# A change to a kernel

A Trainium2 kernel in raw Bass. Each change is traced through the code before it is run; then its result is given, and at the end why.

## The inputs

From the reference program:

~~~python
kernel_name = 'mk_prb_d2_jaxref_r8_1ff470'
~~~

The reference program's inputs, by name, type and shape:

~~~text
L0_attn_x: float32 [32, 256, 128]
L0_attn_Wq: float32 [128, 128]
L0_attn_bq: float32 [128]
L0_attn_Wk: float32 [128, 128]
L0_attn_bk: float32 [128]
L0_attn_Wv: float32 [128, 128]
L0_attn_bv: float32 [128]
L0_attn_Wo: float32 [128, 128]
L0_attn_bo: float32 [128]
L0_attn_g: float32 [16]
L0_attn_Wg1: float32 [64, 128]
L0_attn_bg1: float32 [64]
L0_attn_Wg2: float32 [16, 64]
L0_attn_bg2: float32 [16]
L0_ffn_Wr1: float32 [128, 32]
L0_ffn_br1: float32 [32]
L0_ffn_Wr2: float32 [32, 8]
L0_ffn_br2: float32 [8]
L0_ffn_Ws1: float32 [128, 512]
L0_ffn_bs1: float32 [512]
L0_ffn_Ws2: float32 [512, 128]
L0_ffn_bs2: float32 [128]
L0_ffn_We1: float32 [8, 128, 512]
L0_ffn_be1: float32 [8, 512]
L0_ffn_We2: float32 [8, 512, 128]
L0_ffn_be2: float32 [8, 128]
L1_attn_A_re: float32 [128, 64]
L1_attn_A_im: float32 [128, 64]
L1_attn_log_dt: float32 [128]
L1_attn_C_re: float32 [128, 64]
L1_attn_C_im: float32 [128, 64]
L1_attn_D: float32 [128]
L1_attn_W_out: float32 [128, 256]
L1_attn_b_out: float32 [256]
L1_attn_gamma: float32 [128]
L1_attn_beta: float32 [128]
L1_ffn_attn_nw: float32 [128]
L1_ffn_attn_nb: float32 [128]
L1_ffn_wg: float32 [128, 8]
L1_ffn_inter_w: float32 [8, 128, 512]
L1_ffn_inter_b: float32 [8, 512]
L1_ffn_output_w: float32 [8, 512, 128]
L1_ffn_output_b: float32 [8, 128]
L1_ffn_res_inter_w: float32 [128, 512]
L1_ffn_res_inter_b: float32 [512]
L1_ffn_res_output_w: float32 [512, 128]
L1_ffn_res_output_b: float32 [128]
L1_ffn_res_coef: float32 [128, 2]
~~~

## The kernel

This version passes the check below. Parts that the changes do not touch are left out, as marked.

~~~python
from contextlib import ExitStack, contextmanager
import numpy as np
import concourse.bass as bass
from concourse import mybir
F32 = mybir.dt.float32
F16 = mybir.dt.float16
ALU = mybir.AluOpType
ACT = mybir.ActivationFunctionType
AX = mybir.AxisListType
P = 128
B, T, D = 32, 256, 128
TOKENS = B * T
TILES = TOKENS // P
H, DK = 16, 8
HG = 64
E = 8
EA = E + 1
INTER = 512
KI = INTER // P
CAP = TOKENS // E
R1 = 32
NS = 64
GROUP = 4
GROUPS = TILES // GROUP
GN = GROUP * P
STACK = 4 * DK
VW = 32
PAIRS = H // 2
LOW = 16
CH = 8
LEAD = 3
KPAD = P + T
WCOLS = E + 2
LOT = 256
# ... lines 35 to 41 stand in the diff
P_OUT = P_BIAS + KI
PACK = P_OUT + D
ROW_ID, ROW_DW, ROW_W2, ROW_E1 = D, D + 1, D + 2, D + 3
ROW = D + 4
TINY = 1e-24
NEWTON = 3
ROOT_STEPS = 4 + 3 * NEWTON
EPS = 1e-5
EPS_NW = 1e-12
C_ID, C_TRI, C_JREV, C_LAG, C_MASK = 0, 128, 256, 264, 296
C_COUNT = C_MASK + 128
C_TOKEN = C_COUNT + 72
C_TABLE1 = C_TOKEN + 64
C_END = C_TABLE1 + 32
R_BQKV, R_BOUT, R_GAMMA, R_BETA = 0, 384, 640, 768
R_BO = 896
R_END = R_BO + D
class Chain:
    def __init__(self, engine, sem, first=0):
        self.engine, self.sem, self.first, self.n = engine, sem, first, 0
    def did(self, instruction):
        instruction.then_inc(self.sem, 1)
        self.n += 1
    def settle(self):
        self.engine.wait_ge(self.sem, self.first + self.n)
    def link(self, instruction):
        self.did(instruction)
        self.settle()
@contextmanager
def stage(nc, prefix, names):
    sems = {n: nc.alloc_semaphore(prefix + n) for n in names}
    with nc.Block() as block:
        yield sems, block
    nc.clear_and_free_semaphores(list(sems.values()))
    nc.all_engine_barrier()
def wait_from(engine, sem, value):
    if isinstance(value, int) and value <= 0:
        return
    engine.wait_ge(sem, value)
def staggered(engine, steps, count=GROUPS, buffers=2):
    peeled = 4
    for i in range(peeled):
        for step, lag in steps:
            if i >= lag:
                step(i - lag, (i - lag) % buffers)
    with engine.Fori(0, (count - peeled) // buffers) as r:
        for u in range(buffers):
            for step, lag in steps:
                step(r * buffers + (u + peeled - lag), (u - lag) % buffers)
    for i in range(count, count + max(lag for _, lag in steps)):
        for step, lag in steps:
            if i - lag < count:
                step(i - lag, (i - lag) % buffers)
def build(nc, a, out):
    with ExitStack() as ctx:
        def sb(name, shape, dt=F32):
            return ctx.enter_context(nc.sbuf_tensor(name, shape, dt))
        ps = ctx.enter_context(nc.psum_tensor("ps", [P, 8, 512], F32))
        stream = sb("stream", [P, TILES, D])
        xT = sb("xT", [P, TOKENS])
        cst = sb("cst", [P, C_END])
        rows = sb("rows", [P, R_END])
        ident16 = sb("ident16", [P, P], F16)
        weights = sb("weights", [P, TILES, WCOLS])
        power = sb("power", [P, 2 * GROUP])
        post = sb("post", [P, 1])
        ratio = sb("ratio", [P, TILES])
        pack0 = sb("pack0", [P, PACK])
        rowbuf = sb("rowbuf", [P, TILES, ROW])
        slots = sb("slots", [P, 2, TILES], mybir.dt.int32)
        table = sb("table", [P, LOTS[0]])
        table_int = sb("table_int", [P, LOTS[0]], mybir.dt.int32)
        slot_dram = [nc.dram_tensor(f"slots{i}", [(LOTS[i] * LOT + i * TOKENS), ROW], F32).ap() for i in range(2)]
        y_dram = [nc.dram_tensor(f"y{i}", [3 * TOKENS + LOTS[i] * LOT, D], F32).ap() for i in range(2)]
        kernel_dram = nc.dram_tensor("conv_kernel", [P, KPAD], F32).ap()
        ident = cst[:, C_ID:C_ID + P]
        m = dict(ps=ps, stream=stream, xT=xT, cst=cst, rows=rows, ident=ident, ident16=ident16,
                 weights=weights, power=power, post=post, kernel_dram=kernel_dram, rowbuf=rowbuf,
                 slots=slots, table=table, table_int=table_int, slot_dram=slot_dram, y_dram=y_dram,
                 xn=rowbuf[:, :, 0:D], ratio=ratio, pack0=pack0)
# ... lines 122 to 125 left out
        m["packs_loaded"] = ctx.enter_context(nc.semaphore("packs_loaded"))
# ... lines 127 to 130 left out
        m["packs"] = sb("packs", [P, E, PACK])
        m["y"] = m["packs"][:, :, :].rearrange("p e n -> p (e n)")[:, 0:TILES * D]
# ... lines 133 to 135 left out
        with ExitStack() as layer:
            m["toeplitz"] = layer.enter_context(nc.sbuf_tensor("toeplitz", [P, LEAD, CH, T], F32))
            shared0_and_gate1(nc, a, m)
            middle(nc, a, m, out)
def head(nc, a, m, out):
# ... lines 141 to 152 left out
    with ExitStack() as ctx:
        def sb(name, shape, dt=F32):
            return ctx.enter_context(nc.sbuf_tensor(name, shape, dt))
# ... lines 156 to 175 left out
        sem, block = ctx.enter_context(stage(nc, "k_",
            ("s4_loaded", "cst_loaded", "rows_loaded", "w_loaded", "dt", "args", "expo", "sine", "pair", "pick",
                "dcol", "turned_pair", "copied", "product", "product_out", "zeroed", "cleaned", "blank", "chain",
                "ones", "power", "moments", "rstd", "xn_ready", "turned", "xT_ready", "hidden_ready", "relu_ready",
                "gelu_done", "logits") + tuple(f"x{i}" for i in range(LOADS))))
# ... lines 181 to 192 left out
        def _(sp):
            sp.dma_start(s4[:, :], a["s4"]).then_inc(sem["s4_loaded"], 16)
            for i in range(LOADS):
                some = slice(i * per_load, (i + 1) * per_load)
                sp.dma_start(stream[:, some, :], a["x"].rearrange("(t p) d -> p t d", p=P)[:, some, :])\
# ... lines 198 to 205 left out
            for k in range(SPARE):
# ... lines 207 to 468 left out
def top2(nc, a, m):
    ps, cst = m["ps"], m["cst"]
    logits = ps[:, 4, :].rearrange("p (t e) -> p t e", e=E)
    with ExitStack() as ctx:
        def sb(name, shape, dt=F32):
            return ctx.enter_context(nc.sbuf_tensor(name, shape, dt))
# ... lines 475 to 482 left out
        before = sb("before2", [P, E, TILES])
        lots = sb("lots", [P, 4, E])
        reached = sb("reached", [P, LOTS[0], E])
        sem, block = ctx.enter_context(stage(nc, "t_",
            ("loaded", "args", "expo", "gate", "gated", "mask", "counts", "chain")))
# ... lines 488 to 508 left out
        def _(dve):
# ... lines 510 to 525 left out
            c.did(tt(m["rowbuf"][:, :, ROW_DW], v[3][:, :], v[2][:, :], ALU.subtract))
# ... lines 527 to 549 left out
def attention(nc, a, m):
# ... lines 551 to 553 left out
    with ExitStack() as ctx:
        def sb(name, shape, dt=F32):
            return ctx.enter_context(nc.sbuf_tensor(name, shape, dt))
# ... lines 557 to 567 left out
        on = sb("on", [P, 2, D])
        onT = sb("onT", [P, T])
        sem, block = ctx.enter_context(stage(nc, "a_",
            ("loaded", "v_zero", "v_ready", "qk_projected", "qk_ready", "v_projected", "v_taken", "squared", "summed",
                "norms", "normal", "highs", "stacked", "q_turned", "k_turned", "q_taken", "k_taken", "scores",
                "probs", "pv", "oT_ready", "out_turned", "rsum", "on_ready", "on_turned", "onT_ready", "mixed", "added",
                "scattered")))
# ... lines 575 to 579 left out
        def _(sp):
            sp.dma_start(wqkv[:, :], a["wqkv"]).then_inc(sem["loaded"], 16)
            sp.dma_start(wo[:, :], a["wo"]).then_inc(sem["loaded"], 16)
            sp.dma_start(m["packs"][:, :, :], a["experts0"][:, 0:E, :]).then_inc(m["packs_loaded"], 16)
# ... lines 584 to 729 left out
        def _(pool):
# ... lines 731 to 733 left out
            pool.wait_ge(m["cleared"], 16 * SPARE)
# ... lines 735 to 871 left out
def grouped(nc, a, m, layer):
# ... lines 873 to 876 left out
    with ExitStack() as ctx:
        def sb(name, shape, dt=F32):
            return ctx.enter_context(nc.sbuf_tensor(f"{name}_{layer}", shape, dt))
        packs = m["packs"]
# ... lines 881 to 889 left out
        sem, block = ctx.enter_context(stage(nc, f"r{layer}_",
            ["loaded", "own_ready", "turned", "x_ready", "upped", "hidden_ready", "downed",
                "first_ready", "picked", "weight_ready", "biased", "y_ready", "y_seen", "y_free"]
               + [f"rows{j}" for j in range(UNROLL)] + [f"sent{j}" for j in range(UNROLL)]))
# ... lines 894 to 907 left out
        def _(dve):
            def get_own(t, j):
                dve.wait_ge(sem["downed"], t + 1)
                e = dve.value_load(m["table_int"][0:1, bass.ds(t, 1)], min_val=0, max_val=E - 1)
                dve.tensor_copy(own[:, j, :], packs[:, bass.ds(e, 1), :].rearrange("p e n -> p (e n)"))\
# ... lines 913 to 920 left out
                dve.tensor_tensor(weight[:, j, :], first[:, j, :], rows[:, j, :, ROW_DW], ALU.mult)\
# ... lines 922 to 925 left out
            def take_x(t, j):
# ... lines 927 to 933 left out
                ins.then_inc(sem["x_ready"], 1)
            def put_y(t, j):
# ... lines 936 to 943 left out
                ins.then_inc(sem["y_ready"], 1)
            dve.sem_inc(sem["x_ready"], 2)
            dve.sem_inc(sem["y_ready"], 2)
            dve.sem_inc(sem["weight_ready"], UNROLL)
            dve.wait_ge(sem["loaded"], 16)
            dve.wait_ge(m["packs_loaded"], 16 * (layer + 1))
            staggered(dve, [(get_own, 0), (take_x, 0), (put_y, 2)], lots, UNROLL)
        @block.gpsimd
        def _(pool):
            pool.sem_inc(sem["y_free"], UNROLL)
            def send(t, j):
                pool.wait_ge(sem["y_ready"], t + 3)
                pool.sem_inc(sem["y_seen"], 1)
                for h in range(HALVES):
                    pool.indirect_dma_start(
                        m["y_dram"][layer], bass.IndirectOffsetOnAxis(ap=where[:, j, h:h + 1], axis=0),
                        y[:, j, h, :], None).then_inc(sem[f"sent{j}"], 16)
            def free(t, j):
                pool.wait_ge(sem[f"sent{j}"], t * (16 * HALVES // UNROLL)
# ... lines 963 to 966 left out
        def _(pe):
            pe.sem_inc(sem["downed"], UNROLL)
            pe.sem_inc(sem["upped"], 4)
            def turn(t, j):
                pe.wait_ge(sem[f"rows{j}"], rows_loaded(t, j))
                pe.wait_ge(sem["x_ready"], t + 1)
# ... lines 973 to 975 left out
            def make_hidden(t, j):
                pe.wait_ge(sem["x_ready"], t + 3)
# ... lines 978 to 984 left out
            def make_out(t, j):
                pe.wait_ge(sem["hidden_ready"], t + 3)
                pe.wait_ge(sem["y_ready"], t + 1)
# ... lines 988 to 1007 left out
def shared0_and_gate1(nc, a, m):
    ps, stream, xT, ident, z = m["ps"], m["stream"], m["xT"], m["ident"], m["xn"]
    pack = m["pack0"]
    BUFFERS = 2
    EARLY = 12
    with ExitStack() as ctx:
        def sb(name, shape, dt=F32):
            return ctx.enter_context(nc.sbuf_tensor(name, shape, dt))
# ... lines 1016 to 1024 left out
        sem, block = ctx.enter_context(stage(nc, "e0_",
            ("loaded", "upped", "hidden_ready", "downed", "bias_ready", "summed", "chain", "consumed",
                "raised", "roots", "xn_ready", "z_ready", "turned", "aT_ready", "logits", "kept")
            + tuple(f"routed{u}" for u in range(BUFFERS))))
# ... lines 1029 to 1044 left out
        def _(pool):
            def shift(g):
                pool.wait_ge(sem["kept"], g + 1)
                some = stream[:, tiles(g), :]
                pool.tensor_tensor(some, some, m["rows"][:, R_BETA:R_BETA + D].unsqueeze(1)
# ... lines 1050 to 1061 left out
        def _(pe):
            def make_hidden(g, ks):
                for k in ks:
                    if g:
                        pe.wait_ge(sem["hidden_ready"], (g - 1) * KI + k + 1)
                    pe.matmul(ps[:, k, :], pack[:, P * k:P * k + P], xT[:, columns(g)],
                              start=True, stop=True).then_inc(sem["upped"], 1)
            def make_out(g):
# ... lines 1070 to 1072 left out
                for t in range(GROUP):
                    for k in range(KI):
                        n = P_DOWN + D * k
                        ins = pe.matmul(ps[:, 4, P * t:P * t + P], hidden[:, g % 2, k, P * t:P * t + P],
                                        pack[:, n:n + D], start=(k == 0), stop=(k == KI - 1))
# ... lines 1078 to 1108 left out
        def _(act):
            def activate(g, ks):
                if g >= 2 and 0 in ks:
                    act.wait_ge(sem["downed"], g - 1)
                for k in ks:
                    act.wait_ge(sem["upped"], g * KI + k + 1)
                    act.activation(hidden[:, g % 2, k, :], ps[:, k, :], ACT.Silu,
                                   bias=pack[:, P_BIAS + k:P_BIAS + k + 1]).then_inc(sem["hidden_ready"], 1)
# ... lines 1117 to 1140 left out
        def _(dve):
# ... lines 1142 to 1153 left out
                for k in range(GROUP):
                    ins = ts(xn[:, u, k, :], stream[:, g * GROUP + k, :], mv[:, u, k, 0:1],
                             roots[:, u, 0, k:k + 1], ALU.subtract, ALU.mult)
                ins.then_inc(sem["xn_ready"], 1)
                tt(m["ratio"][:, tiles(g)], spread[:, u, 1, :], roots[:, u, 1, :], ALU.mult)
                dve.wait_ge(sem["xn_ready"], g + 1)
                tt(stream[:, tiles(g), :], stream[:, tiles(g), :], xn[:, u, :, :], ALU.add).then_inc(sem["kept"], 1)
            def take_logits(bank, first, end):
                dve.wait_ge(sem["logits"], end)
                dve.tensor_copy(m["weights"][:, first * GROUP:end * GROUP, 0:E + 2],
                                ps[:, bank, 0:(end - first) * GROUP * (E + 2)].rearrange("p (k e) -> p k e", e=E + 2))
            def add_and_measure(g):
                u = g % 2
                dve.wait_ge(sem["downed"], g + 1)
                tt(result[:, :, :], ps[:, 4, :].rearrange("p (k d) -> p k d", d=D),
                   out_bias[:, :].unsqueeze(1).broadcast_to([P, GROUP, D]), ALU.add).then_inc(sem["summed"], 1)
                dve.wait_ge(sem["summed"], g + 1)
                dve.wait_ge(sem["consumed"], g + 1)
                c.link(tt(stream[:, tiles(g), :], stream[:, tiles(g), :], result[:, :, :], ALU.add))
                for k in range(GROUP):
                    ins = dve.bn_stats(stats[:, k, :], stream[:, g * GROUP + k, :])
                c.link(ins)
                dve.memset(m["post"][:, :], 0.0)
                for k in range(GROUP):
                    ins = dve.bn_aggr(mv[:, u, k, :], stats[:, k, :])
                c.link(ins)
                raised, own = spread[:, u, 0, :], spread[:, u, 1, :]
                c.link(ts(raised, mv[:, u, :, 1], EPS, None, ALU.add))
                c.link(dve.reciprocal(own, raised))
                c.link(tt(own, own, mv[:, u, :, 1], ALU.mult))
                ts(own, own, EPS_NW, None, ALU.add).then_inc(sem["raised"], 1)
            dve.wait_ge(m["pack0_loaded"], 16)
            tt(out_bias[:, :], pack[:, P_OUT:PACK], m["rows"][:, R_BO:R_BO + D], ALU.add)\
                .then_inc(sem["bias_ready"], 1)
            dve.wait_ge(sem["bias_ready"], 1)
            add_routed(0)
            for g in range(GROUPS):
                add_and_measure(g)
                if g + 1 < GROUPS:
                    add_routed(g + 1)
                normalise(g)
            take_logits(7, 0, EARLY)
            take_logits(5, EARLY, GROUPS)
def tile_of(t, k):
    return t[:, bass.ds(k, 1), :].rearrange("p k d -> p (k d)")
def moments(dve, sem, g, source, first, stats, mv, rstd, post, eps):
    for k in range(GROUP):
        ins = dve.bn_stats(stats[:, k, :], tile_of(source, first + k))
    ins.then_inc(sem["stats"], 1)
    dve.wait_ge(sem["stats"], g + 1)
    dve.memset(post[:, :], 0.0)
    for k in range(GROUP):
        ins = dve.bn_aggr(mv[:, k, :], stats[:, k, :])
    ins.then_inc(sem["moments"], 1)
    dve.wait_ge(sem["moments"], g + 1)
    dve.tensor_scalar(rstd, mv[:, :, 1], eps, None, ALU.add).then_inc(sem["raised"], 1)
def inverse_roots(c, x, guess, root):
    dve, bits = c.engine, mybir.dt.int32
    c.link(dve.tensor_scalar(x[:, :], x[:, :], TINY, None, ALU.max))
    c.link(dve.tensor_scalar(guess[:, :].bitcast(bits), x[:, :].bitcast(bits), 1, None, ALU.logical_shift_right))
    c.did(dve.tensor_scalar(root[:, :].bitcast(bits), guess[:, :].bitcast(bits), -1.0, float(0x5f3759df),
                            ALU.mult, ALU.add))
    c.link(dve.tensor_scalar(x[:, :], x[:, :], -0.5, None, ALU.mult))
    for _ in range(NEWTON):
        c.link(dve.tensor_tensor(guess[:, :], root[:, :], root[:, :], ALU.mult))
        c.link(dve.tensor_tensor(guess[:, :], guess[:, :], x[:, :], ALU.mult))
        c.link(dve.scalar_tensor_tensor(root[:, :], guess[:, :], 1.5, root[:, :], ALU.add, ALU.mult))
def inverse_root(pool, sem, g, rstd, power):
    pool.wait_ge(sem["raised"], g + 1)
    pool.tensor_tensor(rstd, rstd, power[:, 0:GROUP], ALU.pow).then_inc(sem["rstd"], 1)
def load_toeplitz(sp, m, q):
    src = bass.AP(m["kernel_dram"].tensor, q * (CH * KPAD), [[1, P], [KPAD, CH], [1, T]])
    sp.dma_start(m["toeplitz"][:, q % LEAD, :, :], src).then_inc(m[f"toeplitz{q % LEAD}"], 16)
def middle(nc, a, m, out):
    ps, stream, xT, ident, rows, cst = m["ps"], m["stream"], m["xT"], m["ident"], m["rows"], m["cst"]
    weights, z0, toeplitz, pack = m["weights"], m["xn"], m["toeplitz"], m["pack0"]
    y = m["y"].rearrange("p (t h) -> p t h", h=D)
    CHUNKS, QUADS = D // CH, CH // 4
    SHARED_OUT = 3
    CONV, TURNED = (4, 5), (6, 7)
# ... lines 1234 to 1240 stand in the diff
        def sb(name, shape, dt=F32):
            return ctx.enter_context(nc.sbuf_tensor(name, shape, dt))
        hidden = sb("h1", [P, 2, KI, GN])
        result = sb("result1", [P, GROUP, D])
        xc = sb("xc", [P, 2, CH, 2, B])
        yb = sb("yb", [P, 2, QUADS, T])
        w_out = sb("w_out", [P, 2 * D])
        nwb = sb("nwb1", [P, 2])
        stats, mv = sb("stats2", [P, GROUP, 6]), sb("mv2", [P, 3, GROUP, 2])
        rstd, offset = sb("rstd2", [P, 3, GROUP]), sb("offset2", [P, 3, GROUP])
        zeros, place1 = sb("zeros4", [P, GROUP]), sb("place1", [P, GROUP])
        token = cst[:, C_TOKEN:C_TOKEN + TILES]
        late = toeplitz[:, :, :, :].rearrange("p b c t -> p (b c t)")
        glu = late[:, 0:3 * GROUP * 2 * D].rearrange("p (u k d) -> p u k d", u=3, d=2 * D)
        n = 3 * GROUP * 2 * D
        z = late[:, n:n + 3 * GN].rearrange("p (u k d) -> p u k d", u=3, d=D)
        yT = late[:, n + 3 * GN:n + 5 * GN].rearrange("p (u n) -> p u n", u=2)
        early = lambda i, e: m["y"][:, 512 * i:512 * i + 64 * e].rearrange("p (t e) -> p t e", e=e)
        gates, mask, place, slot = (early(i, E) for i in range(4))
        before = m["y"][:, 2048:2560].rearrange("p (e t) -> p e t", e=E)
        coef = early(5, 2)
        ones = m["y"][:, 3072:3072 + P]
        v = [m["y"][:, 3584 + 64 * i:3584 + 64 * i + 64] for i in range(4)]
        total = m["y"][:, 4096:4096 + E]
        rows1 = xT[:, 0:ROW_BUFFERS * GROUP * ROW].rearrange("p (u k d) -> p u k d", u=ROW_BUFFERS, d=ROW)
        n = ROW_BUFFERS * GROUP * ROW
        xs = xT[:, n:n + 2 * GN].rearrange("p (u n) -> p u n", u=2)
# ... lines 1268 to 1273 stand in the diff
            tuple(f"rows{j}" for j in range(ROW_BUFFERS)) + tuple(f"sent{j}" for j in range(SENDS)) +
            ("stored", "rows_turned", "x_ready", "y_biased", "y_ready", "loaded", "xc_ready", "convolved", "yb_ready", "turned", "placed",
                "upped", "hidden_ready", "downed", "summed", "evicted",
                "args", "expo", "mask", "counts", "chain", "slots", "zeros",
                "y_turned", "yT_ready", "projected", "biased", "tanh", "gated", "stats", "raised", "rstd", "offset",
                "normal", "scaled", "added", "scattered")))
        tiles = lambda g: slice(g * GROUP, g * GROUP + GROUP)
        @block.sync
        def _(sp):
            sp.dma_start(pack[:, :], a["experts1"][:, E, :]).then_inc(sem["loaded"], 16)
            sp.dma_start(w_out[:, :], a["w_out"]).then_inc(sem["loaded"], 16)
            sp.dma_start(nwb[:, :], a["nwb"]).then_inc(sem["loaded"], 16)
            for q in range(LEAD, CHUNKS):
                sp.wait_ge(sem["convolved"], q - LEAD + 1)
                load_toeplitz(sp, m, q)
            def store(g):
                sp.wait_ge(sem["added"], g + 1)
# ... lines 1291 to 1310 stand in the diff
        @block.gpsimd
        def _(pool):
            def take_chunk(q):
                if q >= 2:
                    pool.wait_ge(sem["convolved"], q - 1)
                for t in range(2):
                    ins = pool.tensor_tensor(
                        xc[:, q % 2, :, t, :], z0[:, t::2, q * CH:q * CH + CH].rearrange("p b c -> p c b"),
                        m["ratio"][:, t::2].unsqueeze(1).broadcast_to([P, CH, B]), ALU.mult)
                ins.then_inc(sem["xc_ready"], 1)
            def scatter(first, n):
                pool.wait_ge(sem["slots"], 1)
                for t in range(first, first + n):
                    scatter_tile(pool, m, 1, t, 0).then_inc(sem["scattered"], 16)
            def root(g):
                u = g % 3
                pool.wait_ge(sem["raised"], g + 1)
                pool.tensor_tensor(rstd[:, u, :], rstd[:, u, :], m["power"][:, 0:GROUP], ALU.pow)\
                    .then_inc(sem["rstd"], 1)
            def add(g):
                pool.wait_ge(sem["scaled"], g + 1)
                pool.wait_ge(sem["evicted"], g + 1)
                some = stream[:, tiles(g), :]
                pool.tensor_tensor(some, some, z[:, g % 3, :, :], ALU.add).then_inc(sem["added"], 1)
            take_chunk(0)
            take_chunk(1)
            for q in range(2, CHUNKS):
                take_chunk(q)
                if q >= CHUNKS - 12:
                    scatter(2 * (q - (CHUNKS - 12)), 2)
            done = 24
            for g in range(GROUPS + 3):
                if 1 <= g <= GROUPS:
                    root(g - 1)
                if g >= 3:
                    add(g - 3)
                if done < TILES:
                    scatter(done, 3)
                    done += 3
                    if done + 3 > TILES:
                        scatter(done, TILES - done)
                        done = TILES
            pool.wait_ge(sem["scattered"], 16 * TILES)
            pool.wait_ge(sem["stored"], 16 * GROUPS)
            for r in range(GROUPS):
                pool.wait_ge(sem["y_ready"], r + 1)
                for k in range(GROUP):
                    pool.indirect_dma_start(
# ... lines 1359 to 1365 stand in the diff
                pe.wait_ge(m[f"toeplitz{q % LEAD}"], 16 * (q // LEAD + 1))
                pe.wait_ge(sem["xc_ready"], q + 1)
                if q >= 2:
                    pe.wait_ge(sem["yb_ready"], q - 1)
                for k in range(QUADS):
                    bank = ps[:, CONV[q % 2], k * T:k * T + T]
                    for r in range(4):
                        pe.matmul(bank[32 * r:32 * r + 32, :], xc[:, q % 2, 4 * k + r, 0, :],
                                  toeplitz[:, q % LEAD, 4 * k + r, :], start=True, stop=False,
                                  tile_position=(0, 32 * r), skip_group_check=True)
                    for r in range(4):
                        ins = pe.matmul(bank[32 * r:32 * r + 32, 0:P], xc[:, q % 2, 4 * k + r, 1, :],
                                        toeplitz[:, q % LEAD, 4 * k + r, P:T], start=False, stop=True,
                                        tile_position=(0, 32 * r), skip_group_check=True)
                ins.then_inc(sem["convolved"], 1)
            def turn(q):
                pe.wait_ge(sem["yb_ready"], q + 1)
                if q < 2:
                    pe.wait_ge(sem["slots"], 1)
                else:
                    pe.wait_ge(sem["placed"], q - 1)
                for t in range(2):
                    for k in range(QUADS):
                        first = (t * QUADS + k) * P
                        ins = pe.transpose(ps[:, TURNED[q % 2], first:first + P], yb[:, q % 2, k, P * t:P * t + P],
                                           ident)
                ins.then_inc(sem["turned"], 1)
            def make_hidden(g):
                r = g - GROUPS
                if g == 0:
                    pe.wait_ge(sem["loaded"], 48)
                if r >= 0:
                    pe.wait_ge(sem["x_ready"], r + 1)
                    pe.wait_ge(m["packs_loaded"], 16 + 16 * (r // PER + 1))
                    own, x = m["packs"][:, r // PER, :], xs[:, r % 2, :]
                else:
                    own, x = pack, xT[:, g * GN:g * GN + GN]
                for k in range(KI):
                    n = g * KI + k
                    if n >= 3:
                        pe.wait_ge(sem["hidden_ready"], n - 2)
                    pe.matmul(ps[:, n % 3, :], own[:, P * k:P * k + P], x,
                              start=True, stop=True).then_inc(sem["upped"], 1)
            def make_out(g):
                own = m["packs"][:, (g - GROUPS) // PER, :] if g >= GROUPS else pack
                pe.wait_ge(sem["hidden_ready"], (g + 1) * KI)
                if g:
                    pe.wait_ge(sem["summed"], g)
                for t in range(GROUP):
                    for k in range(KI):
                        n = P_DOWN + D * k
                        ins = pe.matmul(ps[:, SHARED_OUT, P * t:P * t + P], hidden[:, g % 2, k, P * t:P * t + P],
                                        own[:, n:n + D], start=(k == 0), stop=(k == KI - 1))
                ins.then_inc(sem["downed"], 1)
            def turn_rows(r):
                pe.wait_ge(sem[f"rows{r % ROW_BUFFERS}"], 16 * (r // ROW_BUFFERS + 1))
                if r < 2:
                    pe.wait_ge(sem["biased"], GROUPS)
                else:
                    pe.wait_ge(sem["x_ready"], r - 1)
                for k in range(GROUP):
                    ins = pe.transpose(ps[:, ROW_TURN[r % 2], P * k:P * k + P],
                                       rows1[:, r % ROW_BUFFERS, k, 0:D], ident)
                ins.then_inc(sem["rows_turned"], 1)
            def half(i):
                if i == 0:
                    make_hidden(0)
                elif i == 2 * ALL - 1:
                    make_out(ALL - 1)
                elif i % 2:
                    make_hidden((i + 1) // 2)
                    if GROUPS <= (i + 1) // 2 + 1 < ALL:
                        turn_rows((i + 1) // 2 + 1 - GROUPS)
                else:
                    make_out(i // 2 - 1)
            def turn_y(g):
                if g == 0:
                    pe.wait_ge(sem["placed"], CHUNKS)
                if g >= 2:
                    pe.wait_ge(sem["yT_ready"], g - 1)
                for k in range(GROUP):
                    ins = pe.transpose(ps[:, GLU_TURN[g % 2], P * k:P * k + P], y[:, g * GROUP + k, :], ident)
                ins.then_inc(sem["y_turned"], 1)
            def project(g):
                pe.wait_ge(sem["yT_ready"], g + 1)
                if g:
                    pe.wait_ge(sem["biased"], g)
                for k in range(GROUP):
                    ins = pe.matmul(ps[:, GLU[k // 2], (k % 2) * 2 * D:(k % 2) * 2 * D + 2 * D],
                                    yT[:, g % 2, P * k:P * k + P], w_out[:, :], start=True, stop=True)
                ins.then_inc(sem["projected"], 1)
            convolve(0)
            half(0)
            count(pe, m, sem, mask, ones, COUNTS)
            half(1)
            convolve(1)
            half(2)
            for q in range(2, CHUNKS):
                turn(q - 2)
                convolve(q)
                if q % 2:
                    half(3 + q // 2 - 1)
            turn(CHUNKS - 2)
            half(10)
            turn(CHUNKS - 1)
            done = 11
            for g in range(GROUPS):
                turn_y(g)
                half(done)
                done += 1
                project(g)
                if g in (5, 11):
                    half(done)
                    done += 1
            for i in range(done, 2 * ALL):
                half(i)
        @block.scalar
        def _(act):
# ... lines 1484 to 1489 left out
            def activate(g):
                own = m["packs"][:, (g - GROUPS) // PER, :] if g >= GROUPS else pack
# ... lines 1492 to 1503 left out
            def take_yT(g):
                act.wait_ge(sem["y_turned"], g + 1)
# ... lines 1506 to 1538 left out
            done = 11
            for g in range(GROUPS):
                take_yT(g)
                if g >= 1:
                    gate(g - 1)
                half(done)
                done += 1
                if g >= 2:
                    normalise(g - 2)
                if g in (5, 11):
                    half(done)
                    done += 1
            half(done)
            gate(GROUPS - 1)
            normalise(GROUPS - 2)
            normalise(GROUPS - 1)
            for i in range(done + 1, 2 * ALL):
                half(i)
        @block.vector
        def _(dve):
            c = Chain(dve, sem["chain"])
            tt, ts, stt = dve.tensor_tensor, dve.tensor_scalar, dve.scalar_tensor_tensor
            wide = lambda t: t.unsqueeze(2).broadcast_to([P, TILES, E])
            def choose():
                jrev = cst[:, C_JREV:C_JREV + E].unsqueeze(1).broadcast_to([P, TILES, E])
                rowbuf = m["rowbuf"]
                c.did(dve.memset(ones, 1.0))
                softmax_parts(c, dve, (sem["expo"], 1), sem["args"], weights[:, :, 0:E], v[0], gates, v[1])
                softmax_parts(c, dve, (sem["expo"], 2), sem["args"], weights[:, :, E:E + 2], v[2], coef, v[3])
                first_of(c, dve, mask, gates, v[0], v[1], jrev)
                dve.engine_nop().then_inc(sem["mask"], 1)
                c.did(ts(rowbuf[:, :, ROW_E1], v[1], -1.0, float(E), ALU.mult, ALU.add))
                c.did(ts(rowbuf[:, :, ROW_ID], token, float(TOKENS), None, ALU.add))
                c.did(dve.memset(rowbuf[:, :, ROW_W2], 0.0))
                c.did(tt(gates, gates, mask, ALU.mult))
                dve.wait_ge(sem["counts"], 1)
                places(c, dve, ps, ones, before, place, total, COUNTS)
                c.link(tt(slot, mask, place, ALU.mult))
                c.link(dve.tensor_reduce(v[2], slot, AX.X, ALU.add))
                c.link(ts(v[3], v[2], float(CAP), None, ALU.is_lt))
                c.link(stt(v[2], rowbuf[:, :, ROW_E1], float(CAP), v[2], ALU.mult, ALU.add))
                c.link(tt(v[2], v[2], rowbuf[:, :, ROW_ID], ALU.subtract))
                c.link(tt(v[2], v[2], v[3], ALU.mult))
                c.link(tt(v[2], v[2], rowbuf[:, :, ROW_ID], ALU.add))
                c.did(dve.tensor_copy(m["slots"][:, 0, :], v[2]))
                c.did(dve.tensor_copy(m["table"][:, 0:LOTS[1]], cst[:, C_TABLE1:C_TABLE1 + LOTS[1]]))
                c.did(dve.tensor_copy(m["table_int"][:, 0:LOTS[1]], cst[:, C_TABLE1:C_TABLE1 + LOTS[1]]))
                c.link(ts(place, place, float(CAP), None, ALU.is_lt))
                c.link(tt(place, place, wide(coef[:, :, 1]), ALU.mult))
                c.link(tt(gates, gates, place, ALU.mult))
                c.did(dve.tensor_reduce(rowbuf[:, :, ROW_DW], gates, AX.X, ALU.add))
                c.link(dve.tensor_copy(weights[:, :, E], coef[:, :, 0]))
                dve.engine_nop().then_inc(sem["slots"], 1)
            def put_chunk(q):
                dve.wait_ge(sem["turned"], q + 1)
                for t in range(2):
                    half_bank = ps[:, TURNED[q % 2], t * CH * B:(t + 1) * CH * B]
                    ins = dve.tensor_copy(y[:, t::2, q * CH:q * CH + CH].rearrange("p b c -> p c b"),
                                          half_bank.rearrange("p (c b) -> p c b", b=B))
                ins.then_inc(sem["placed"], 1)
            def evict(g):
                dve.wait_ge(sem["downed"], g + 1)
                if g:
                    dve.wait_ge(sem["evicted"], g)
                tt(result[:, :, :], ps[:, SHARED_OUT, :].rearrange("p (k d) -> p k d", d=D),
                   pack[:, P_OUT:PACK].unsqueeze(1).broadcast_to([P, GROUP, D]), ALU.add).then_inc(sem["summed"], 1)
                dve.wait_ge(sem["summed"], g + 1)
                for k in range(GROUP):
                    t = g * GROUP + k
                    ins = stt(stream[:, t, :], result[:, k, :], weights[:, t, E:E + 1], stream[:, t, :],
                              ALU.mult, ALU.add)
                ins.then_inc(sem["evicted"], 1)
            def half(i):
                if i and i % 2 == 0:
                    evict(i // 2 - 1)
            def take_rows(r):
                dve.wait_ge(sem["rows_turned"], r + 1)
                if r >= 2:
                    dve.wait_ge(sem["upped"], (GROUPS + r - 1) * KI)
                if r >= SENDS:
# ... lines 1619 to 1624 stand in the diff
                    .then_inc(sem["x_ready"], 1)
            def put_y(r):
                dve.wait_ge(sem["downed"], GROUPS + r + 1)
                some = routed[:, r % SENDS, :, :]
                tt(some, ps[:, SHARED_OUT, :].rearrange("p (k d) -> p k d", d=D),
                   m["packs"][:, r // PER, P_OUT:PACK].unsqueeze(1).broadcast_to([P, GROUP, D]), ALU.add)\
                    .then_inc(sem["summed"], 1)
# ... lines 1632 to 1638 stand in the diff
                if g >= 3:
                    dve.wait_ge(sem["normal"], g - 2)
                tt(glu[:, g % 3, :, :], ps[:, GLU[0]:GLU[0] + 2, :].rearrange("p k (j d) -> p (k j) d", d=2 * D),
                   rows[:, R_BOUT:R_BOUT + 2 * D].unsqueeze(1).broadcast_to([P, GROUP, 2 * D]), ALU.add)\
                    .then_inc(sem["biased"], 1)
            def gate_and_measure(g):
                u = g % 3
                dve.wait_ge(sem["tanh"], g + 1)
                value = glu[:, u, :, 0:D]
                stt(value, glu[:, u, :, D:2 * D], 1.0, value, ALU.add, ALU.mult).then_inc(sem["gated"], 1)
                dve.wait_ge(sem["gated"], g + 1)
                for k in range(GROUP):
                    ins = dve.bn_stats(stats[:, k, :], glu[:, u, k, 0:D])
                c.link(ins)
                dve.memset(m["post"][:, :], 0.0)
                for k in range(GROUP):
                    ins = dve.bn_aggr(mv[:, u, k, :], stats[:, k, :])
                c.link(ins)
                ts(rstd[:, u, :], mv[:, u, :, 1], 4 * EPS, None, ALU.add).then_inc(sem["raised"], 1)
            def make_offset(g):
                u = g % 3
                dve.wait_ge(sem["rstd"], g + 1)
                c.link(tt(offset[:, u, :], mv[:, u, :, 0], rstd[:, u, :], ALU.mult))
                tt(offset[:, u, :], zeros[:, :], offset[:, u, :], ALU.subtract).then_inc(sem["offset"], 1)
            def scale(g):
                dve.wait_ge(sem["normal"], g + 1)
                tt(z[:, g % 3, :, :], z[:, g % 3, :, :],
                   rows[:, R_GAMMA:R_GAMMA + D].unsqueeze(1).broadcast_to([P, GROUP, D]), ALU.mult)\
                    .then_inc(sem["scaled"], 1)
            c.did(dve.memset(zeros[:, :], 0.0))
            choose()
            dve.wait_ge(sem["loaded"], 48)
            half(2)
            for q in range(2, CHUNKS):
                put_chunk(q - 2)
                if q % 2:
                    half(3 + q // 2 - 1)
            put_chunk(CHUNKS - 2)
            half(10)
            put_chunk(CHUNKS - 1)
            done = 11
            for g in range(GROUPS):
                if g >= 3:
                    scale(g - 3)
                if g >= 1:
                    gate_and_measure(g - 1)
                half(done)
                done += 1
                if g >= 1:
                    make_offset(g - 1)
                add_bias(g)
                if g in (5, 11):
                    half(done)
                    done += 1
            scale(GROUPS - 3)
            gate_and_measure(GROUPS - 1)
            make_offset(GROUPS - 1)
            take_rows(0)
            evict(GROUPS - 2)
            scale(GROUPS - 2)
            scale(GROUPS - 1)
            take_rows(1)
            evict(GROUPS - 1)
            for r in range(GROUPS):
                if r + 2 < GROUPS:
                    take_rows(r + 2)
                put_y(r)
def constants():
    c = np.zeros((P, C_END), np.float32)
    c[:, C_ID:C_ID + P] = np.eye(P)
    c[:, C_TRI:C_TRI + P] = np.triu(np.ones((P, P)), 1)
    c[:, C_JREV:C_JREV + E] = E - np.arange(E)
    down = np.arange(LOW)[::-1]
    c[:, C_LAG:C_LAG + 2 * LOW] = np.concatenate([down, LOW * down])
    c[:, C_COUNT:C_COUNT + LOTS[0]] = np.arange(LOTS[0])
    c[:, C_TOKEN:C_TOKEN + TILES] = np.arange(TILES) * P + np.arange(P)[:, None]
    c[:, C_TABLE1:C_TABLE1 + LOTS[1]] = np.arange(LOTS[1]) * LOT // CAP
    c[:, C_MASK:C_MASK + P] = np.kron(np.eye(8), np.ones((LOW, LOW)))
    return c
def arrange(i):
# ... lines 1719 to 1722 left out
    def pack(up, shared_up, down, shared_down, bias, shared_bias, out, shared_out):
# ... lines 1724 to 1728 left out
    r = {
# ... lines 1730 to 1743 left out
        "experts0": pack(*(f("L0_ffn_" + n) for n in ("We1", "Ws1", "We2", "Ws2", "be1", "bs1", "be2", "bs2"))),
# ... lines 1745 to 1747 left out
        "experts1": pack(*(f("L1_ffn_" + n) for n in ("inter_w", "res_inter_w", "output_w", "res_output_w",
# ... lines 1749 to 1752 left out
def kernel(**inputs):
# ... lines 1754 to 1758 left out
    out = nc.dram_tensor("out", (TOKENS + SPARE * BLANK * P, D), F32, kind="ExternalOutput").ap()
# ... lines 1760 to 1762 left out
~~~

## The check

Each version is built for the chip and then run in the instruction-level simulator with its race detector on. The run must end, and the outputs must be finite and agree with the reference within bounds. A version can fail by a data race, a semaphore race, a deadlock, NaN or inf, wrong values, a read of memory that it has not written, or a refusal by the build. The simulator fills memory that was never written with NaN and refuses most reads of bytes that still belong to an earlier tile. The race detector takes semaphore waits and drains, with what follows from them, as order. Queue order serves between TensorE's matmuls and transposes, except in the row-tile case below; on another engine it does not order a compute instruction's write after an earlier compute instruction's read, whatever the distance. It also counts as data races, when nothing orders them, two engines on one PSUM bank and 32-partition quadrant, reads included; two matmuls from different row tiles of one tiling mode into one bank and quadrant; and two Pool instructions in which different Q7 cores both read or both write the same 16 partitions, the cores being counted from each operand's start partition. A wait on an engine's compute instruction covers its earlier compute instructions. Most reads of SBUF or PSUM bytes last written under another tensor's name are refused, padding included.

## Change 1, to the kernel above

~~~diff
--- before.py
+++ after.py
@@ -35,7 +35,7 @@
 LOTS = (2 * TOKENS // LOT + E, TOKENS // LOT)
 UNROLL = 4
 BLANK = 8
-SPARE = 3
+SPARE = 4
 BLANK_CHUNKS = [(i, k) for i in range(2) for k in range(LOTS[i] * LOT // (BLANK * P))]
 P_DOWN = INTER
 P_BIAS = P_DOWN + KI * D
@@ -1234,7 +1234,7 @@
     GLU_TURN, GLU = (4, 7), (5, 6)
     COUNTS = (6, 7)
     ROW_TURN = (4, 5)
-    ROW_BUFFERS, SENDS = 3, 4
+    ROW_BUFFERS, SENDS = 3, 6
     ALL = 2 * GROUPS
     PER = GROUPS // E
     with ExitStack() as ctx:
@@ -1268,6 +1268,7 @@
         n += 2 * GN
         routed = xT[:, n:n + SENDS * GN].rearrange("p (u k d) -> p u k d", u=SENDS, d=D)
         where = sb("where1", [P, SENDS, GROUP], mybir.dt.int32)
+        share = sb("share1", [P, SENDS, GROUP])
         slots = m["slot_dram"][1][0:TOKENS, :].rearrange("(g p k) d -> g p (k d)", p=P, k=GROUP)
         final = out[0:TOKENS, :].rearrange("(t p) d -> p t d", p=P)
         sem, block = ctx.enter_context(stage(nc, "m_",
@@ -1291,20 +1292,23 @@
                 sp.dma_start(final[:, tiles(g), :], stream[:, tiles(g), :]).then_inc(sem["stored"], 16)
             def load_rows(r):
                 if r >= ROW_BUFFERS:
-                    sp.wait_ge(sem["y_ready"], r - ROW_BUFFERS + 1)
+                    sp.wait_ge(sem["x_ready"], r - ROW_BUFFERS + 1)
                 sp.dma_start(rows1[:, r % ROW_BUFFERS, :, :].rearrange("p k d -> p (k d)"), slots[r, :, :])\
                   .then_inc(sem[f"rows{r % ROW_BUFFERS}"], 16)
+            def load_pack(e):
+                sp.dma_start(m["packs"][:, e, :], a["experts1"][:, e, :]).then_inc(m["packs_loaded"], 16)
             for g in range(GROUPS - 6):
                 store(g)
-            sp.wait_ge(sem["y_turned"], GROUPS)
-            for e in range(E):
-                sp.dma_start(m["packs"][:, e, :], a["experts1"][:, e, :]).then_inc(m["packs_loaded"], 16)
             sp.wait_ge(sem["scattered"], 16 * TILES)
             sp.wait_ge(sem["upped"], GROUPS // 2 * KI)
             for r in range(ROW_BUFFERS):
                 load_rows(r)
+            sp.wait_ge(sem["y_turned"], GROUPS)
+            load_pack(0)
             for g in range(GROUPS - 6, GROUPS):
                 store(g)
+            for e in range(1, E):
+                load_pack(e)
             for r in range(ROW_BUFFERS, GROUPS):
                 load_rows(r)
             sp.wait_ge(sem["stored"], 16 * GROUPS)
@@ -1359,7 +1363,7 @@
                         out, bass.IndirectOffsetOnAxis(ap=where[:, r % SENDS, k:k + 1], axis=0),
                         routed[:, r % SENDS, k, :], None, compute_op=ALU.add).then_inc(sem[f"sent{r % SENDS}"], 16)
             for j in range(SENDS):
-                pool.wait_ge(sem[f"sent{j}"], 16 * GROUP * (GROUPS // SENDS))
+                pool.wait_ge(sem[f"sent{j}"], 16 * GROUP * len(range(j, GROUPS, SENDS)))
         @block.tensor
         def _(pe):
             def convolve(q):
@@ -1619,6 +1623,7 @@
                     dve.wait_ge(sem[f"sent{r % SENDS}"], 16 * GROUP * (r // SENDS))
                 some = rows1[:, r % ROW_BUFFERS, :, :]
                 area = float(BLANK * P * (r // 2 % SPARE))
+                dve.tensor_copy(share[:, r % SENDS, :], some[:, :, ROW_DW])
                 c.link(stt(place1[:, :], some[:, :, ROW_W2], -area, some[:, :, ROW_ID], ALU.mult, ALU.add))
                 ts(where[:, r % SENDS, :], place1[:, :], -float(TOKENS), None, ALU.add)
                 ts(xs[:, r % 2, :], ps[:, ROW_TURN[r % 2], :], nwb[:, 0:1], nwb[:, 1:2], ALU.mult, ALU.add)\
@@ -1632,7 +1637,7 @@
                 dve.wait_ge(sem["summed"], GROUPS + r + 1)
                 for k in range(GROUP):
                     ins = ts(routed[:, r % SENDS, k, :], routed[:, r % SENDS, k, :],
-                             rows1[:, r % ROW_BUFFERS, k, ROW_DW:ROW_DW + 1], None, ALU.mult)
+                             share[:, r % SENDS, k:k + 1], None, ALU.mult)
                 ins.then_inc(sem["y_ready"], 1)
             def add_bias(g):
                 dve.wait_ge(sem["projected"], g + 1)
~~~

### Trace

1. The hunks in order.
- `SPARE` 3 -> 4: size of `out`, the clear loop, the wait on `cleared`, and `area`.
- `SENDS` 4 -> 6: `routed`, `where`, the `sent{j}` semaphores.
- New tile `share` [P, 6, 4] F32.
- SP: `load_rows` waits on `x_ready` instead of `y_ready`. Loads of rows 0..2 move ahead of `y_turned`; pack 0 precedes stores 10..15; packs 1..7 follow them.
- Pool: the closing waits use `len(range(j, GROUPS, SENDS))`.
- DVE `take_rows`: copies `ROW_DW` into `share`.
- DVE `put_y`: takes its scalar from `share`.

2. `SPARE`. `out` has 8192 + 4·1024 = 12288 rows. `area` is 1024·(r//2 % 4), at most 3072, and each area has 1024 rows, so the four areas fit exactly. The clear is `for k in range(SPARE)` and the wait is `16 * SPARE`. The loop body is left out; both printed counts use the same name, so 64 is expected where 48 was.

3. Can two accumulating sends meet on a blank row? An area returns for the same parity after 8 groups. `take_rows(r + 2)` precedes `put_y(r)`, and for r+2 >= 6 it waits for the sends of r-4. Send r waits `y_ready` r+1, so groups r-4 and older have landed for r up to 13, and groups 9 and older for r=14 and r=15. Distances 7 and 8 are closed. Neighbours r and r+1 share an area as before; their blank ids are set in lines left out, and neither parity nor chunking of them was edited. The Trainium skill's DMA page warns that an accumulate beside another access of the same bytes loses data; stores to real rows are closed by `pool.wait_ge(sem["stored"], 16 * GROUPS)`.

4. `SENDS` and the space in `xT`. rows1 is 3·4·132 = 1584 floats, xs ends at 2608, and routed takes 6·512 = 3072, ending at 5680 of 8192. Routed now covers columns of shared groups up to 11. Can `put_y(0)` overwrite xT that PE still reads? It waits `downed` >= 17, issued by `make_out(16)`, after all `make_hidden(g)` for g < 16. Closed. For r=0..5 routed slots are fresh; r=6 waits `sent0` >= 64, r=12 waits 128, r=15 waits `sent3` >= 128 (groups 3 and 9). Each `sent{j}` has only one group in flight, because the next one needs that wait first, so a full sum is what is waited for.

5. Closing waits on Pool: j=0..3 have 3 groups each (192), j=4,5 have 2 (128); total 16 groups. The formula agrees with the increments of 4·16 per group. The old form would have given 2 for j=0; the new one does not.

6. `share` operands. The copy reads rows1 at stride 132, [P,4] F32 in SBUF, and writes [P,4]; legal on DVE. `share[:, r % SENDS, k:k + 1]` is a [P,1] F32 pointer scalar, legal. Who writes it before the read? `take_rows(r)` does, and the next line is `c.link(stt(...))`, whose wait covers the earlier copy. The Trainium skill's VectorE page says a pointer scalar read without a wait is stale; here the link stands between.

7. Write of `share` after the earlier read: take_rows(6) writes slot 0, which put_y(0) read. DVE queue order does not count. `dve.wait_ge(sem[f"sent{r % SENDS}"], ...)` stands before the copy. `sent0` reaches 64 only after Pool waited `y_ready` >= 1, and that increment is on the last `ts` of put_y(0). Ordered. `where` slot 0 has the same guard, and the sends reading it have finished.

8. `load_rows(r)` with `x_ready`. r=3 waits `x_ready` >= 1, r=15 waits 13. Readers of buffer 0 before load 3: PE `turn_rows(0)`, the share copy, and the stt. Is any later reader left? `put_y` now reads `share` only. The increment is on the `ts` to xs, behind the copy and the linked stt, and DVE waited `rows_turned` >= 1 for the transposes. Closed. `rows{j}` never has two loads in flight, because load 3 needs x_ready 1, which needs PE to have waited rows0 >= 16.

9. Rows 0..2 now load before `y_turned`. Destination: xT columns 0..1583, shared groups 0..3. `sp.wait_ge(sem["upped"], GROUPS // 2 * KI)` is 32, so groups 0..7 are done; closed without `y_turned`. Source: `scattered` >= 1024 is the sum of all 64 scatters, so all slots have landed.

10. Packs lie over `m["y"]` (8192 of 9248 floats). Pack 0 and all later ones still follow `sp.wait_ge(sem["y_turned"], GROUPS)`, the last PE transpose of y. The early temporaries there (gates, coef, ones, v) end before `slots`, which PE waited for in `turn(0)`. No pack starts earlier than this.

11. `packs_loaded`: make_hidden for r waits 16 + 16·(r//2 + 1): 32 for r=0,1, 48 for r=2. Several pack loads share this semaphore. On the chip the Trainium skill warns that such counts may mix. Could that be a new semaphore race? Packs 0..7 were already issued back to back with the same waits and no completion wait between, and still come in order 0..7 on SP; the edit only puts stores between pack 0 and the rest, so it adds no new pair of loads in flight. For r=0 the wait for 32 can be met only by loads already in the old set.

12. Deadlock with the new SP order. Does anything before stores 10..15 need those stores? `scattered`: Pool scatters 24 tiles in the convolution and 3 per trip, reaching 64 at g=12, with add(9) in the same trip. Stores 0..9 need only `added` 10. `upped` 32 and `y_turned` 16 come from PE and need none of those stores. Closed.
 - store(15) needs added 16, hence evict(15), which stands after take_rows(1) on DVE. That needs `turn_rows(1)`, issued at i=31 after `make_hidden(16)`, which waits pack 0 (32) and x_ready 1. Pack 0 is issued before the stores, and rows 0,1 too. make_out(15) at i=32 needs summed 15 from evict(14), which follows take_rows(0) only.
 - So had pack 0 followed the stores there would be a cycle; it does not.

13. Pack 1 follows store(15). Until then PE needs make_hidden(17) (r=1, pack 0), then at i=35 make_hidden(18) waits 48. evict(15) needs only make_out(15) at i=32, earlier on PE. Closed. turn_rows(2), at i=33, uses rows2, already loaded. load_rows(3) comes after the packs and waits x_ready 1; turn_rows(3) at i=35 waits for it after pack 1. No cycle.

14. Sends against stores: Pool starts sends after stored 256. take_rows(6), in trip r=4, waits `sent0` 64, needing only put_y(0) and the stores. Stores do not need take_rows(6). Closed; SP load 6 waits x_ready 4, available.

15. Space and semaphores. `where` grows 32 bytes and `share` adds 96; small growth, and the full total cannot be formed with allocations left out. The middle stage now has about 46 semaphores, of the 256 on the core, of which some are reserved.

16. Weighing. No fault was found. The riskiest new access is the reload of rows1 after `x_ready`; the copy into `share` ahead of the linked stt, with put_y reading only `share`, closes it. The tightest order is pack 0 before stores 10..15, closed by `load_pack(0)` standing first. What remains is the clear loop in lines left out. The forecast is that it passes.

Verdict before the run: it passes the check (chance of passing: 86 in 100).

### Result

The version failed with a semaphore race.

~~~text
SemaphoreRace: PE (I-12718) waits for semaphore $106 packs_loaded >= 48, which can be met by SP (I-11074) (incremented it to 48) and also by SP (I-11080) (incremented it to 144): on hardware the wait may pass after either.
~~~

## Trying a fix

PE's wait for 48 is `make_hidden(18)`, r=2: 16 from `experts0`, 16 each from packs 0 and 1. SP's increment to 48 is pack 1's, that to 144 pack 7's. `load_pack(1)` to `load_pack(7)` are issued with no wait between; engines finish apart, so later packs' increments can fill the count before pack 1 has landed. Previously rows 0..2 were queued behind every pack, so `x_ready` likely placed all packs before this wait; moving `load_rows` ahead removed that, and step 11 missed it. The wait must count every load in flight. Asking for 144 from r=2 does so and keeps the new SP order. The wait for 32 may stay: pack 1 follows store(15), hence evict(15), `make_out(15)` and PE's first wait for 32.

~~~diff
--- before.py
+++ after.py
@@ -1401,5 +1401,5 @@
                 if r >= 0:
                     pe.wait_ge(sem["x_ready"], r + 1)
-                    pe.wait_ge(m["packs_loaded"], 16 + 16 * (r // PER + 1))
+                    pe.wait_ge(m["packs_loaded"], 16 + 16 * (E if r >= PER else 1))
                     own, x = m["packs"][:, r // PER, :], xs[:, r % 2, :]
                 else:
~~~

From r=2 the wait asks for 16 + 16·8 = 144, the whole total, so no uncounted increment remains; r=0 and r=1 still ask for 32, which pack 0 alone supplies. SP issues packs 1 to 7 after store(15) without any further wait on PE, so no cycle arises. No space or semaphore is added. The remaining risk is a second fault among the reordered loads or sends; the traced guards there hold. Chance of passing: 88 in 100.

The patched version passed the check.

The run confirms that asking for 144 from r=2 removes the refusal; nothing was run on a chip. It cures the fault but adds more order than needed: group 18, which needs only pack 1, now waits for packs 2 to 7 as well, so that overlap is given up. "The wait must count every load in flight" is too strong: a semaphore per pack would also do. "which pack 0 alone supplies" omits the 16 from `experts0`.

## Why change 1 failed

Unless increments that the waiting engine already knows to have landed meet the wait, a DMA's increment that a wait for a count leaves out is safe only if it is ordered after the wait or after the increments that the wait counts; this is how the check treats counts. What likely protected the old lines is that on the chip each engine's semaphore write lands after its earlier writes, so rows loaded behind the packs vouched for them, given the same 16 engines.

The trace in hindsight. Step 11 went wrong. It cited the chip's warning, then closed it with "it adds no new pair of loads in flight", as if the race depended only on which pack loads overlap one another. What counted was whether their increments were ordered against PE's wait.

Following `x_ready` back through `rows_turned` to `rows0` would have shown that the row loads once queued behind the packs had moved ahead of them.

Step 11 also gave the wait for 48 at r=2, but argued by name only for r=0, the safe case. At r=2, step 13 named the wait for 48 beside the issue of the packs after `store(15)`, but tested it only for deadlock. Step 16 took over the closure of step 11 when it found no fault.

To carry over. When a change moves other DMAs across a run of loads that share one counting semaphore, find what orders each of those increments against each intermediate wait, or after the increments that the wait counts, and check it again for every wait value. If a later load can still be in flight at the wait, and its increment is not ordered after the counted ones, the count does not name the load.
